# A change to a kernel

A Trainium2 kernel in Tile. Each change is traced through the code before it is run; then its result is given, and at the end why.

## The inputs

The reference program's inputs, by name, type and shape:

~~~text
x: float32 [2, 512, 128]
cond_1024: float32 [2, 128]
ctx_1024: float32 [2, 154, 128]
mask_BxS_bf0: bool [2, 512]
mask_BxS2_bf0: bool [2, 154]
L0_xcond_q_mu: float32 [1, 1, 128]
L0_xcond_q_logsig: float32 [1, 1, 128]
L0_xcond_lnkv_g: float32 [128]
L0_xcond_lnkv_b: float32 [128]
L0_xcond_lnq_g: float32 [128]
L0_xcond_lnq_b: float32 [128]
L0_xcond_lnm_g: float32 [128]
L0_xcond_lnm_b: float32 [128]
L0_xcond_lnp_g: float32 [128]
L0_xcond_lnp_b: float32 [128]
L0_xcond_wk: float32 [128, 128]
L0_xcond_bk: float32 [128]
L0_xcond_wv: float32 [128, 128]
L0_xcond_bv: float32 [128]
L0_xcond_wq: float32 [128, 128]
L0_xcond_bq: float32 [128]
L0_xcond_wu: float32 [128, 128]
L0_xcond_bu: float32 [128]
L0_xcond_w1: float32 [128, 128]
L0_xcond_b1: float32 [128]
L0_xcond_w2: float32 [128, 128]
L0_xcond_b2: float32 [128]
L0_ffn_router_w: float32 [8, 128]
L0_ffn_expert_w1: float32 [8, 512, 128]
L0_ffn_expert_w2: float32 [8, 128, 512]
L1_xcond_ln1_w: float32 [128]
L1_xcond_ln1_b: float32 [128]
L1_xcond_ln2_w: float32 [128]
L1_xcond_ln2_b: float32 [128]
L1_xcond_Wq: float32 [1024, 128]
L1_xcond_Wkv: float32 [2048, 128]
L1_xcond_Wo: float32 [128, 1024]
L1_ffn_gate_W: float32 [8, 128]
L1_ffn_gate_b: float32 [8]
L1_ffn_wi_W: float32 [512, 128]
L1_ffn_wi_b: float32 [512]
L1_ffn_wo_W: float32 [128, 512]
L1_ffn_wo_b: float32 [128]
L1_ffn_lora_A: float32 [8, 4, 128]
L1_ffn_lora_B: float32 [8, 512, 4]
L2_xcond_n1_w: float32 [6, 256, 128]
L2_xcond_n1_b: float32 [6, 256]
L2_xcond_n2_w: float32 [6, 256, 128]
L2_xcond_n2_b: float32 [6, 256]
L2_xcond_n3_w: float32 [6, 256, 128]
L2_xcond_n3_b: float32 [6, 256]
L2_xcond_qkv_w: float32 [6, 384, 128]
L2_xcond_so_w: float32 [6, 128, 128]
L2_xcond_cq_w: float32 [6, 128, 128]
L2_xcond_ck_w: float32 [6, 128, 128]
L2_xcond_cv_w: float32 [6, 128, 128]
L2_xcond_co_w: float32 [6, 128, 128]
L2_xcond_f1_w: float32 [6, 512, 128]
L2_xcond_f1_b: float32 [6, 512]
L2_xcond_f2_w: float32 [6, 128, 512]
L2_xcond_f2_b: float32 [6, 128]
L2_ffn_w_gate: float32 [384, 128]
L2_ffn_w_up: float32 [384, 128]
L2_ffn_w_down: float32 [128, 384]
L3_xcond_n1_w: float32 [6, 256, 128]
L3_xcond_n1_b: float32 [6, 256]
L3_xcond_n2_w: float32 [6, 256, 128]
L3_xcond_n2_b: float32 [6, 256]
L3_xcond_n3_w: float32 [6, 256, 128]
L3_xcond_n3_b: float32 [6, 256]
L3_xcond_qkv_w: float32 [6, 384, 128]
L3_xcond_so_w: float32 [6, 128, 128]
L3_xcond_cq_w: float32 [6, 128, 128]
L3_xcond_ck_w: float32 [6, 128, 128]
L3_xcond_cv_w: float32 [6, 128, 128]
L3_xcond_co_w: float32 [6, 128, 128]
L3_xcond_f1_w: float32 [6, 512, 128]
L3_xcond_f1_b: float32 [6, 512]
L3_xcond_f2_w: float32 [6, 128, 512]
L3_xcond_f2_b: float32 [6, 128]
L3_ffn_gate_query: float32 [16, 128]
L3_ffn_log_temp: float32 []
L3_ffn_w1: float32 [16, 128, 512]
L3_ffn_b1: float32 [16, 512]
L3_ffn_w2: float32 [16, 512, 128]
L3_ffn_b2: float32 [16, 128]
~~~

## The kernel

This version passes the check below. Parts that the changes do not touch are left out, as marked.

~~~python
import math
from contextlib import ExitStack
import concourse.bass as bass
import concourse.tile as tile
from concourse import bass_isa, mybir
from concourse._compat import with_exitstack
from concourse.masks import make_identity
# ... lines 8 to 13 stand in the diff
PSUM = bass.MemoryType.PSUM
P = 128
D = 128
B = 2
S = 512
NT = S // P
T = B * NT
SC = 154
CP = 77
NC = SC // CP
LN_EPS = 1e-5
# ... lines 25 to 33 stand in the diff
COL = {n: i for i, n in enumerate(COLS)}
ROWS = ["q_mu", "q_logsig", "bu", "b2", "lnp_g", "lnp_b", "bv", "cond0", "cond1", "gate_b"]
ROW = {n: i for i, n in enumerate(ROWS)}
LAYER = {}
# ... lines 38 to 50 stand in the diff
class Kernel:
    def __init__(self, ctx, tc, io):
        self.tc, self.nc, self.io = tc, tc.nc, io
        nc = self.nc
        self.big = ctx.enter_context(tc.tile_pool(name="ps_big", bufs=2, space=PSUM))
        self.ms = ctx.enter_context(tc.tile_pool(name="ps_ms", bufs=3, space=PSUM))
        self.av = ctx.enter_context(tc.tile_pool(name="ps_av", bufs=1, space=PSUM))
# ... lines 58 to 64 stand in the diff
            nc.sync.dma_start(self.X[:, b * NT:(b + 1) * NT, :], io["x"][b].rearrange("(n p) d -> p n d", p=P))
        self.ctx_tok = c.tile([CP, B * NC, D], F32, name="ctx_tok")
        nc.scalar.dma_start(self.ctx_tok, io["ctx"].rearrange("b (c p) d -> p (b c) d", p=CP))
        self.cv = c.tile([P, len(COLS)], F32, name="cv")
        nc.scalar.dma_start(self.cv, io["cols"])
        self.rv = c.tile([P, len(ROWS), D], F32, name="rv")
        nc.gpsimd.dma_start(self.rv, io["rows"].partition_broadcast(P))
        self.k = c.tile([P, CONST_W], F32, name="k")
# ... lines 73 to 83 stand in the diff
        return self.cv[:rows, COL[name]:COL[name] + 1]
    def row(self, name, rows=P):
        return self.rv[:rows, ROW[name], :]
    def bank(self, rows=P):
        t = self.ms.tile([P, 512], F32, name="ms")
        return t[:rows]
    def banks(self):
        return self.big.tile([P, 1024], F32, name="big")
    def evac(self, out, in_, which):
        if which:
            self.nc.scalar.copy(out, in_)
        else:
            self.nc.vector.tensor_copy(out, in_)
    def layernorm(self, out, src, rows, n):
# ... lines 98 to 108 left out
        for i in range(n):
            nc.vector.tensor_scalar(out[:rows, i, :], src[:rows, i, :], mv[:rows, i, 0:1], rs[:rows, i:i + 1],
                                    ALU.subtract, ALU.mult)
    def transposed(self, src, n=NT, rows=P):
        ps = self.bank()
        for i in range(n):
            self.nc.tensor.transpose(ps[:, i * rows:(i + 1) * rows], src[:rows, i, :], self.ident[:rows, :rows])
        return ps[:, :n * rows]
    def add_back(self, dst, ps, bias=None, ev=1):
        nc = self.nc
        t = self.ln.tile([P, S], F32, name="back")
        if bias is None:
            self.evac(t, ps, ev)
        else:
            nc.vector.tensor_scalar(t, ps, bias, None, ALU.add)
        pt = self.bank()
# ... lines 125 to 132 stand in the diff
        ps = self.transposed(self.normed(b, src))
        t = self.ln.tile([P, S], F32, name="nrm_t", bufs=3)
        if scale is None:
# ... lines 136 to 139 left out
    def context(self):
        nc, c = self.nc, self.const
        self.ctx_raw_t = c.tile([P, B, SC], F32, name="ctx_raw_t")
        self.ctx_nrm_t = c.tile([P, B, SC], F32, name="ctx_nrm_t")
        ps = self.transposed(self.ctx_tok, B * NC, CP)
        nc.vector.tensor_copy(self.ctx_raw_t.rearrange("p b s -> p (b s)"), ps)
        nrm = self.ln.tile([P, B * NC, D], F32, name="nrm")
# ... lines 147 to 165 stand in the diff
        with self.tc.tile_pool(name="s0", bufs=1) as one, self.tc.tile_pool(name="s0w", bufs=2) as two:
            w = one.tile([P, 6, D], F32, name="w0")
            nc.scalar.dma_start(w, self.io["w0"])
# ... lines 169 to 172 left out
            kT = one.tile([P, B * SC], F32, name="kT")
# ... lines 174 to 180 left out
            nc.vector.tensor_tensor(v, ps[:CP].rearrange("p (i d) -> p i d", d=D),
                                    self.row("bv", CP).unsqueeze(1).to_broadcast([CP, B * NC, D]), ALU.add)
            sig = one.tile([P, D], F32, name="sig")
            nc.scalar.activation(sig, self.row("q_logsig"), AF.Exp)
            def wide(ap):
# ... lines 186 to 192 stand in the diff
                nc.gpsimd.tensor_tensor(cls, self.row("b2"), self.row(f"cond{b}"), ALU.add)
                for it in range(3):
                    snT = self.normed_t(0, slots, self.col("lnq_g"), self.col("lnq_b"))
# ... lines 196 to 199 left out
                    qT = two.tile([P, S], F32, name="qT")
                    nc.scalar.activation(qT, ps, AF.Identity, bias=self.col("bq"))
                    attn = two.tile([CP, NC, S], F32, name="attn")
                    for c in range(NC):
                        at = b * SC + c * CP
# ... lines 205 to 228 left out
                    s1 = two.tile([P, NT, D], F32, name="s1")
# ... lines 230 to 233 left out
                    s1c = two.tile([P, NT, D], F32, name="s1c")
# ... lines 235 to 237 left out
                    hT = two.tile([P, S], F32, name="hT0")
                    nc.scalar.activation(hT, ps, AF.Gelu, bias=self.col("b1"))
                    ps = self.bank()
# ... lines 241 to 247 stand in the diff
    def top_experts(self, pool, sc, n):
        nc = self.nc
        v8 = pool.tile([P, T, 8], F32, name="v8")
        i8 = pool.tile([P, T, 8], U32, name="i8")
# ... lines 252 to 257 left out
    def one_hot(self, out, idx):
        self.nc.vector.tensor_tensor(out, self.k[:, CONST["iota"]][:, 0:8].unsqueeze(1).to_broadcast([P, T, 8]),
                                     idx.unsqueeze(2).to_broadcast([P, T, 8]), ALU.is_equal)
# ... lines 261 to 267 stand in the diff
            nc.vector.tensor_copy(sel, self.ident[:E, :E].unsqueeze(2).to_broadcast([E, E, P]))
            nT = [one.tile([P, S], F32, name=f"nT1{b}") for b in range(B)]
# ... lines 270 to 285 left out
            W = one.tile([P, T, E], F32, name="W1")
# ... lines 287 to 292 left out
            for b in range(B):
                ps = self.bank(E)
                for i in range(NT):
                    nc.tensor.transpose(ps[:, i * P:(i + 1) * P], W[:, b * NT + i, :], self.ident)
# ... lines 297 to 303 stand in the diff
                    for pair in range(FC // 2):
                        ps = self.banks()
                        for j in range(2):
                            f = 2 * pair + j
# ... lines 308 to 322 left out
            for b in range(B):
                pt = self.bank()
# ... lines 325 to 328 left out
    def stage2(self):
        nc, X = self.nc, self.X
        DH = 64
        NK = SC + S
        chunks = [(0, CP), (CP, CP)] + [(SC + i * P, P) for i in range(NT)]
        NCH = len(chunks)
        with self.tc.tile_pool(name="s2", bufs=1) as one, self.tc.tile_pool(name="s2w", bufs=2) as two, \
                self.tc.tile_pool(name="s2p", bufs=3) as three:
            wq = one.tile([P, 1024], F32, name="wq2")
            wkv = one.tile([P, 2048], F32, name="wkv2")
            wo = one.tile([P, 8, D], F32, name="wo2")
# ... lines 340 to 394 left out
                        av = self.av.tile([P, 512], F32, name="av")
# ... lines 396 to 415 left out
                yps = self.av.tile([P, 512], F32, name="av")
# ... lines 417 to 424 left out
    def stage3(self):
        nc, X = self.nc, self.X
        E, R = 8, 4
        ER = E * R
        with self.tc.tile_pool(name="s3", bufs=1) as one, self.tc.tile_pool(name="s3w", bufs=2) as two:
            ga = one.tile([P, E + ER], F32, name="ga3")
            wi = one.tile([P, DFF], F32, name="wi3")
            wo = one.tile([P, DFF], F32, name="wo3")
# ... lines 433 to 454 left out
            for b in range(B):
# ... lines 456 to 460 left out
                hT = two.tile([P, FC, S], F32, name="hT3")
                for f in range(FC):
# ... lines 463 to 465 left out
                    nc.scalar.activation(hT[:, f, :], ps, AF.Relu, bias=self.col(f"wi_b{f}"))
                yps = self.av.tile([P, 512], F32, name="av")
                for f in range(FC):
# ... lines 469 to 636 stand in the diff
        nc.vector.tensor_reduce(m, src, AX.X, ALU.max, apply_absolute_value=True)
        s = pool.tile([P, 1], F32, name=f"qs_{name}")
        nc.gpsimd.partition_all_reduce(s, m, P, bass_isa.ReduceOp.max)
        nc.vector.tensor_scalar(s, s, 1.0 / 32767.0, 1e-12, ALU.mult, ALU.max)
# ... lines 641 to 648 left out
    def stage5(self):
        nc, X = self.nc, self.X
        OC, BL, NB = 3, 32, 36
        with self.tc.tile_pool(name="s5", bufs=1) as one:
# ... lines 653 to 694 left out
            for b in range(B):
                ps = self.bank()
                for o in range(OC):
                    at = (o * B + b) * S
                    nc.tensor.matmul(ps, lhsT=wT[:, 2, o, :], rhs=gate[:, at:at + S], start=o == 0, stop=o == OC - 1)
                self.add_back(X[:, b * NT:(b + 1) * NT, :], ps)
    def stage7(self):
        nc, X, k = self.nc, self.X, self.k
        E, CAP, ITERS = 16, 32, 6
# ... lines 704 to 710 stand in the diff
            nc.scalar.dma_start(b1, self.io["b17"])
            b2 = one.tile([P, 4, D], F32, name="b27")
            for j in range(4):
                nc.gpsimd.dma_start(b2[32 * j:32 * j + 32], self.io["b27"][j].partition_broadcast(32))
# ... lines 715 to 722 left out
            for b in range(B):
                nT = two.tile([P, S], F32, name="nT7")
                self.evac(nT, self.transposed(n7[:, b * NT:(b + 1) * NT, :]), b)
                for i in range(NT):
                    at = i * BE + b * E
                    nc.tensor.matmul(tps[:, at:at + E], lhsT=nT[:, i * P:(i + 1) * P], rhs=gq, start=True, stop=True)
            t0 = two.tile([P, T, E], F32, name="t7")
            nc.vector.tensor_scalar(t0.rearrange("p t e -> p (t e)"), tps[:, :T * E], rt, None, ALU.mult)
            src = t0
            for it in range(ITERS):
                m = self.small.tile([P, T], F32, name="m7")
                s = self.small.tile([P, T], F32, name="s7")
# ... lines 735 to 745 left out
                mr = self.small.tile([P, 1], F32, name="mr7")
# ... lines 747 to 753 left out
                if it < ITERS - 1:
# ... lines 755 to 757 left out
                    src = tps[:, :T * E].rearrange("p (t e) -> p t e", e=E)
# ... lines 759 to 784 left out
            for b in range(B):
# ... lines 786 to 788 left out
                for i in range(NT):
                    at = CONST["iota_p"].start + i
# ... lines 791 to 795 left out
                pt = two.tile([P, 4, S], F32, name="put7")
                for q in range(4):
                    at = b * 4 + q
                    nc.vector.tensor_scalar(pt[:, q, :], iota, cols[:, 0, at:at + 1], cols[:, 1, at:at + 1], ALU.is_equal, ALU.mult)
# ... lines 800 to 806 stand in the diff
                for f in range(FC):
                    nc.tensor.matmul(ps[:, f * 64:(f + 1) * 64], lhsT=w[:, f * P:(f + 1) * P], rhs=rhs, start=True, stop=True)
                hb = two.tile([P, FC, B * CAP], F32, name="hb7")
                nc.vector.tensor_tensor(hb, ps[:, :FC * 64].rearrange("p (f x) -> p f x", f=FC),
                                        b1[:, e, :].unsqueeze(2).to_broadcast([P, FC, B * CAP]), ALU.add)
                hT = two.tile([P, FC, B * CAP], F32, name="hT7")
                nc.scalar.activation(hT, hb, AF.Gelu_apprx_tanh)
                q, j = divmod(e, 4)
                for b in range(B):
                    at = b * S + q * D
# ... lines 817 to 830 left out
def build(ctx: ExitStack, tc: tile.TileContext, io):
    kern = Kernel(ctx, tc, io)
    for b in range(B):
        tc.nc.sync.dma_start(io["out"][b].rearrange("(n p) d -> p n d", p=P), kern.X[:, b * NT:(b + 1) * NT, :])
def _layers(np, pre, inp):
    def g(name):
# ... lines 837 to 847 stand in the diff
    out[:, CONST["iota"]] = np.arange(512, dtype=np.float32)
    out[:, CONST["iota_p"]] = np.arange(P, dtype=np.float32)[:, None] + P * np.arange(NT, dtype=np.float32)
# ... lines 850 to 859 stand in the diff
        return np.asarray(inp[name])
    def chunks(a):
# ... lines 862 to 868 stand in the diff
    cols |= {f"wi_b{f}": g("L1_ffn_wi_b")[f * P:(f + 1) * P] for f in range(FC)}
    cols |= {"wo_b": g("L1_ffn_wo_b"), "cond0": cond[0], "cond1": cond[1]}
    rows = {n: g(f"L0_xcond_{n}").reshape(D) for n in ("q_mu", "q_logsig", "bu", "b2", "lnp_g", "lnp_b", "bv")}
    gate_b = g("L1_ffn_gate_b")
    rows |= {"cond0": cond[0], "cond1": cond[1], "gate_b": np.concatenate([gate_b, np.zeros(D - 8, np.float32)])}
# ... lines 874 to 881 stand in the diff
        "w0": np.stack([g(f"L0_xcond_{n}") for n in ("wk", "wv", "wq", "wu", "w1", "w2")], 1),
        "router": g("L0_ffn_router_w").T,
        "w1": np.concatenate([g("L0_ffn_expert_w1").transpose(0, 2, 1), chunks(g("L0_ffn_expert_w2").transpose(0, 2, 1))], 2),
        "wq2": g("L1_xcond_Wq").T,
        "wkv2": g("L1_xcond_Wkv").T,
        "wo2": chunks(g("L1_xcond_Wo").T).reshape(P, 8, D),
        "ga3": np.concatenate([g("L1_ffn_gate_W").T, g("L1_ffn_lora_A").reshape(32, D).T], 1),
        "wi3": g("L1_ffn_wi_W").T,
# ... lines 890 to 895 stand in the diff
        "gq7": g("L3_ffn_gate_query").T,
        "b17": g("L3_ffn_b1").reshape(16, FC, P).transpose(2, 0, 1),
        "b27": g("L3_ffn_b2").reshape(4, 4, D).transpose(1, 0, 2),
        "log_temp": g("L3_ffn_log_temp").reshape(1, 1),
# ... lines 900 to 902 left out
def kernel(**inputs):
# ... lines 904 to 907 left out
    arrays, io = {}, {}
    for name, a in _arrays(np, inputs).items():
        arrays[f"in_{name}"] = a
        io[name] = nc.dram_tensor(f"in_{name}", a.shape, mybir.dt.from_np(a.dtype), kind="ExternalInput").ap()
    io["out"] = nc.dram_tensor("out_x", (B, S, D), F32, kind="ExternalOutput").ap()
# ... lines 913 to 916 left out
~~~

## The check

Each version is built for the chip and then run in the instruction-level simulator with its race detector on. The run must end, and the outputs must be finite and agree with the reference within bounds. A version can fail by a data race, a semaphore race, a deadlock, NaN or inf, wrong values, a read of memory that it has not written, or a refusal by the build. The simulator fills memory that was never written with NaN and refuses most reads of bytes that still belong to an earlier tile. Tile gives a tile its slot at its first write; tiles of one tag take their slots in the order in which the code first writes them, while other ready work may be reordered; a deadlock over slots is found when the kernel is built. The race detector takes semaphore waits and drains, with what follows from them, as order. Queue order serves between TensorE's matmuls and transposes, except in the row-tile case below; on another engine it does not order a compute instruction's write after an earlier compute instruction's read, whatever the distance. It also counts as data races, when nothing orders them, two engines on one PSUM bank and 32-partition quadrant, reads included; two matmuls from different row tiles of one tiling mode into one bank and quadrant; and two Pool instructions in which different Q7 cores both read or both write the same 16 partitions, the cores being counted from each operand's start partition. A wait on an engine's compute instruction covers its earlier compute instructions. Most reads of SBUF or PSUM bytes last written under another tensor's name are refused, padding included.

## Change 1, to the kernel above

~~~diff
--- before.py
+++ after.py
@@ -8,6 +8,7 @@
 F32 = mybir.dt.float32
 U32 = mybir.dt.uint32
 U8 = mybir.dt.uint8
+BF16 = mybir.dt.bfloat16
 AF = mybir.ActivationFunctionType
 ALU = mybir.AluOpType
 AX = mybir.AxisListType
@@ -25,9 +26,23 @@
 MAGIC = 12582912.0
 NEG = -1e30
 STAGES = range(8)
-NL, H, HD, HG = 6, 16, 8, 4
+NL, H, HD = 6, 16, 8
 DFF = 512
 FC = DFF // P
+NL_RUN = NL
+LAG = 2
+P_BUFS = 5
+OFFSET = 75.0
+PAIRS = H // 2
+TERMS_Q = (0, 0, 0, 1, 1, 2)
+TERMS_K = (0, 1, 2, 0, 1, 0)
+ROW_NEG = 16 * len(TERMS_Q)
+ROW_MAX = ROW_NEG + 2
+ROW_ZERO = ROW_MAX + 6
+ROWS_ALL = ROW_ZERO + 2
+CXP, NCX = 103, 3
+CX = [(c * CXP, min(CXP, 2 * SC - c * CXP)) for c in range(NCX)]
+CX_HEADS = ((0, 0), (1, 0), (1, 1), (2, 1))
 COLS = ["lnkv_g", "lnkv_b", "lnq_g", "lnq_b", "lnm_g", "lnm_b", "bk", "bq", "b1",
         "ln1_w", "ln1_b", "ln2_w", "ln2_b", "wo_b", "wi_b0", "wi_b1", "wi_b2", "wi_b3",
         "cond0", "cond1"]
@@ -38,13 +53,13 @@
 _at = 0
 for _n, _w in (("n1", 256), ("n2", 256), ("n3", 256), ("q", 128), ("k", 128), ("v", 128), ("so", 128),
                ("cq", 128), ("ck", 128), ("cv", 128), ("co", 128), ("f1", 512), ("f2", 512),
-               ("nb", 6), ("f1b", 4), ("f2b", 1)):
+               ("qs", 128), ("ks", 128), ("cqs", 128), ("cks", 128), ("nb", 6), ("f1b", 4)):
     LAYER[_n] = slice(_at, _at + _w)
     _at += _w
 LAYER_W = _at
 CONST = {}
 _at = 0
-for _n, _w in (("iota", 512), ("iota_p", NT), ("cos", NT * 4), ("sin", NT * 4), ("cos_c", NC * 4), ("sin_c", NC * 4)):
+for _n, _w in (("iota", 512), ("iota_p", NT), ("cos", S), ("sin", S), ("cx", 6)):
     CONST[_n] = slice(_at, _at + _w)
     _at += _w
 CONST_W = _at
@@ -58,7 +73,7 @@
         self.const = ctx.enter_context(tc.tile_pool(name="const", bufs=1))
         self.ln = ctx.enter_context(tc.tile_pool(name="ln", bufs=2))
         self.small = ctx.enter_context(tc.tile_pool(name="small", bufs=4))
-        self.expert = ctx.enter_context(tc.tile_pool(name="expert", bufs=3))
+        self.att = ctx.enter_context(tc.tile_pool(name="att", bufs=1))
         c = self.const
         self.X = c.tile([P, T, D], F32, name="X")
         for b in range(B):
@@ -73,11 +88,15 @@
         nc.sync.dma_start(self.k, io["consts"])
         self.ident = c.tile([P, P], F32, name="ident")
         make_identity(nc, self.ident)
+        self.ident_b = c.tile([P, P], BF16, name="ident_b")
+        nc.vector.tensor_copy(self.ident_b, self.ident)
+        self.cos, self.sin = self.k[:, CONST["cos"]], self.k[:, CONST["sin"]]
         self.ones = c.tile([P, P], F32, name="ones")
         nc.gpsimd.memset(self.ones, 1.0)
         self.mhalf = c.tile([P, T], F32, name="mhalf")
         nc.gpsimd.memset(self.mhalf, -0.5)
         self.context()
+        self.attention_setup()
         for stage in [getattr(self,f"stage{i}") for i in STAGES]:
             stage()
     def col(self, name, rows=P):
@@ -125,8 +144,8 @@
         for i in range(NT):
             nc.tensor.transpose(pt[:, i * P:(i + 1) * P], t[:, i * P:(i + 1) * P], self.ident)
         nc.vector.tensor_tensor(dst, dst, pt.rearrange("p (n d) -> p n d", d=D), ALU.add)
-    def normed(self, b, src, name="nrm"):
-        t = self.ln.tile([P, NT, D], F32, name=name)
+    def normed(self, b, src, name="nrm", pool=None):
+        t = (pool or self.ln).tile([P, NT, D], F32, name=name)
         self.layernorm(t, src[:, b * NT:(b + 1) * NT, :], P, NT)
         return t
     def normed_t(self, b, src, scale=None, bias=None):
@@ -147,19 +166,9 @@
         self.layernorm(nrm, self.ctx_tok, CP, B * NC)
         ps = self.transposed(nrm, B * NC, CP)
         nc.vector.tensor_copy(self.ctx_nrm_t.rearrange("p b s -> p (b s)"), ps)
-        self.mneg = c.tile([P, T], F32, name="mneg")
-        self.mneg_c = c.tile([CP, B * NC], F32, name="mneg_c")
-        self.mbias = c.tile([P, T], F32, name="mbias")
-        self.mbias_c = c.tile([CP, B * NC], F32, name="mbias_c")
-        for src, neg, bias, rows, n in ((self.io["mask"], self.mneg, self.mbias, P, T),
-                                        (self.io["mask_c"], self.mneg_c, self.mbias_c, CP, B * NC)):
-            w = self.small.tile([P, T // 4], U32, name="mask_w")
-            nc.sync.dma_start(w[:rows, :n // 4], src)
-            u = w.bitcast(U8)
-            f = self.small.tile([P, T], F32, name="mask_f")
-            nc.vector.tensor_copy(f[:rows, :n], u[:rows, :n])
-            nc.vector.tensor_scalar(neg, f[:rows, :n], NEG, None, ALU.mult)
-            nc.vector.tensor_scalar(bias, f[:rows, :n], -3e38, None, ALU.mult)
+        self.ctx_two = c.tile([P, B, 2 * SC], F32, name="ctx_two")
+        for x in range(2):
+            nc.vector.tensor_copy(self.ctx_two[:, :, x * SC:(x + 1) * SC], self.ctx_raw_t)
     def stage0(self):
         nc, X = self.nc, self.X
         scale = math.sqrt(D)
@@ -186,7 +195,7 @@
                 return ap.unsqueeze(1).to_broadcast([P, NT, D])
             for b in range(B):
                 tok = slice(b * NT, (b + 1) * NT)
-                slots = self.normed(b, X, name=f"slots{b}")
+                slots = self.normed(b, X, f"slots{b}", two)
                 nc.vector.tensor_tensor(slots, slots, wide(sig), ALU.mult)
                 nc.vector.tensor_tensor(slots, slots, wide(self.row("q_mu")), ALU.add)
                 cls = one.tile([P, D], F32, name=f"cls{b}")
@@ -241,7 +250,7 @@
                     for i in range(NT):
                         nc.tensor.matmul(ps[:, i * D:(i + 1) * D], lhsT=hT[:, i * P:(i + 1) * P], rhs=w2, start=True, stop=True)
                     nc.vector.tensor_tensor(s1c, ps.rearrange("p (n d) -> p n d", d=D), s1c, ALU.add)
-                    slots = self.normed(0, s1c, name=f"slots{b}")
+                    slots = self.normed(0, s1c, f"slots{b}", two)
                     nc.vector.tensor_tensor(slots, slots, wide(self.row("lnp_g")), ALU.mult)
                     nc.vector.tensor_tensor(slots, slots, wide(self.row("lnp_b")), ALU.add)
                 nc.vector.tensor_tensor(X[:, tok, :], X[:, tok, :], slots, ALU.add)
@@ -261,7 +270,8 @@
     def stage1(self):
         nc, X = self.nc, self.X
         E = 8
-        with self.tc.tile_pool(name="s1", bufs=1) as one, self.tc.tile_pool(name="s1w", bufs=2) as two:
+        with self.tc.tile_pool(name="s1", bufs=1) as one, self.tc.tile_pool(name="s1w", bufs=2) as two, \
+                self.tc.tile_pool(name="s1e", bufs=3) as three:
             rw = one.tile([P, E], F32, name="rw")
             nc.scalar.dma_start(rw, self.io["router"])
             sel = one.tile([E, E, P], F32, name="sel")
@@ -297,7 +307,7 @@
                 nc.vector.tensor_copy(wT[:, b, :], ps)
             acc = one.tile([P, B, S], F32, name="acc1")
             for e in range(E):
-                w = self.expert.tile([P, 1024], F32, name="ew")
+                w = three.tile([P, 1024], F32, name="ew")
                 nc.sync.dma_start(w, self.io["w1"][e])
                 for b in range(B):
                     hT = two.tile([P, FC, S], F32, name="hT1")
@@ -469,168 +479,291 @@
                     nc.tensor.matmul(yps, lhsT=wo[:, f * P:(f + 1) * P], rhs=hT[:, f, :], start=f == 0, stop=f == FC - 1)
                 self.add_back(X[:, b * NT:(b + 1) * NT, :], yps, bias=self.col("wo_b"))
     def stage4(self):
-        self.transformer(self.io["layers2"])
+        self.transformer(self.io["layers2"], self.io["f2b2"])
     def stage6(self):
-        self.transformer(self.io["layers3"])
-    def rope(self, pool, dst, ps, cos, sin, rows, n):
+        self.transformer(self.io["layers3"], self.io["f2b3"])
+    def attention_setup(self):
+        with self.tc.tile_pool(name="att0", bufs=1) as pool:
+            self.stacks(pool)
+    def stacks(self, t0):
+        nc, c = self.nc, self.att
+        self.qs, self.ks, self.kc = [], [], []
+        ones = t0.tile([3, PAIRS, S], BF16, name="st_ones")
+        nc.vector.memset(ones, 1.0)
+        mw = t0.tile([PAIRS, (B * S) // 4], U32, name="mask_w")
+        mcw = t0.tile([PAIRS, (B * SC) // 4], U32, name="mask_cw")
+        nc.sync.dma_start(mw, self.io["mask"].partition_broadcast(PAIRS))
+        nc.sync.dma_start(mcw, self.io["mask_c"].partition_broadcast(PAIRS))
+        rows = []
+        for name, w, n in (("m", mw, B * S), ("mc", mcw, B * SC)):
+            f = t0.tile([PAIRS, n], F32, name=f"mask_f{name}")
+            nc.vector.tensor_copy(f, w.bitcast(U8))
+            two = []
+            for i, v in enumerate((NEG, -3e38)):
+                t = t0.tile([PAIRS, n], BF16, name=f"mask_{name}{i}")
+                nc.vector.tensor_scalar(t, f, v, None, ALU.mult)
+                two.append(t)
+            rows.append(two)
+        for b in range(B):
+            q = c.tile([ROWS_ALL, PAIRS, S], BF16, name=f"qs{b}")
+            k = c.tile([ROWS_ALL, PAIRS, 2, S], BF16, name=f"ks{b}")
+            kc = c.tile([ROWS_ALL, PAIRS, 2, SC], BF16, name=f"kc{b}")
+            nc.vector.memset(q, 1.0)
+            for t, n, (neg, zero) in ((k, S, rows[0]), (kc, SC, rows[1])):
+                nc.gpsimd.memset(t, 0.0)
+                for j in range(2):
+                    nc.sync.dma_start(t[ROW_MAX + j:ROW_MAX + 6:2, :, j, :], ones[:, :, :n])
+                    for r, m in ((ROW_NEG, neg), (ROW_ZERO, zero)):
+                        nc.sync.dma_start(t[r + j:r + j + 1, :, j, :], m[:, b * n:(b + 1) * n])
+            self.qs.append(q), self.ks.append(k), self.kc.append(kc)
+    def parts(self, pool, name, src, n):
         nc = self.nc
-        x = ps.rearrange("p (n g f) -> p n g f", n=n, f=4)
-        a = pool.tile([P, NT, 2 * H, 4], F32, name="rope_a")[:rows, :n]
-        s = pool.tile([P, NT, 2 * H, 4], F32, name="rope_s")[:rows, :n]
-        nc.vector.tensor_tensor(a, x, cos.unsqueeze(2).to_broadcast([rows, n, 2 * H, 4]), ALU.mult)
-        nc.vector.tensor_tensor(s, x, sin.unsqueeze(2).to_broadcast([rows, n, 2 * H, 4]), ALU.mult)
-        a, s = (t.rearrange("p n (h two) f -> p n h two f", two=2) for t in (a, s))
-        nc.gpsimd.tensor_tensor(dst[:, :, :, 0:4], a[:, :, :, 0, :], s[:, :, :, 1, :], ALU.subtract)
-        nc.gpsimd.tensor_tensor(dst[:, :, :, 4:8], a[:, :, :, 1, :], s[:, :, :, 0, :], ALU.add)
-    def attend(self, pools, Y, b, qT, kT, vp, keys, nk, bias, wo, mp):
+        t = pool.tile([P, 3, n], BF16, name=f"{name}_p")
+        r = pool.tile([P, n], F32, name=f"{name}_r", bufs=1)
+        nc.scalar.copy(t[:, 0, :], src)
+        nc.gpsimd.tensor_tensor(r, src, t[:, 0, :], ALU.subtract)
+        nc.scalar.copy(t[:, 1, :], r)
+        nc.gpsimd.tensor_tensor(t[:, 2, :], r, t[:, 1, :], ALU.subtract)
+        return t
+    def rope(self, pool, name, x, turned, n):
+        nc = self.nc
+        a = pool.tile([P, n], F32, name=f"{name}_a")
+        s = pool.tile([P, n], F32, name=f"{name}_s", bufs=1)
+        nc.vector.tensor_tensor(a, x, self.cos[:, :n], ALU.mult)
+        nc.vector.tensor_tensor(s, turned, self.sin[:, :n], ALU.mult)
+        nc.gpsimd.tensor_tensor(a, a, s, ALU.add)
+        return a
+    def stack_q(self, b, p):
+        for t, i in enumerate(TERMS_Q):
+            self.nc.sync.dma_start(self.qs[b][16 * t:16 * t + 16], p[:, i, :])
+    def stack_k(self, dst, p, at, n):
+        for t, i in enumerate(TERMS_K):
+            for j in range(2):
+                r = 16 * t + 8 * j
+                self.nc.sync.dma_start(dst[r:r + 8, :, j, :], p[64 * j:64 * j + 64, i, at:at + n])
+    def put_max(self, pool, b, nm, half):
+        nc = self.nc
+        G = PAIRS // 2
+        mp = pool.tile([P, NT, 3, 2, G], BF16, name="mp")
+        r = pool.tile([P, 2, G, NT], F32, name="mr")
+        dst = [mp[:, :, p].rearrange("q i j g -> q (j g) i") for p in range(3)]
+        nmf, rf = (t.rearrange("q j g i -> q (j g) i") for t in (nm, r))
+        nc.vector.tensor_copy(dst[0], nmf)
+        nc.vector.tensor_tensor(rf, nmf, dst[0], ALU.subtract)
+        nc.vector.tensor_copy(dst[1], rf)
+        nc.vector.tensor_tensor(dst[2], rf, dst[1], ALU.subtract)
+        ps = self.ms.tile([P, 1024], BF16, name="ms")[:6 * G, :S]
+        for i in range(NT):
+            nc.tensor.transpose(ps[:, i * P:(i + 1) * P], mp[:, i].rearrange("q p j g -> q (p j g)"), self.ident_b)
+        t = pool.tile([6 * G, S], BF16, name="mT")
+        nc.vector.tensor_copy(t, ps)
+        nc.sync.dma_start(self.qs[b][ROW_MAX:ROW_MAX + 6, half * G:half * G + G, :], t)
+    def attend(self, pools, Y, b, ks, vp, cross, wo):
         nc, two, three = self.nc, *pools
-        R = HD + HG + 1
-        rows, nch = keys
-        for g in range(HG):
-            for j in range(4):
-                r = slice(32 * j, 32 * j + R)
-                out = mp[:, :, 32 * j + HD + g]
-                if nk == S:
-                    for i in range(NT):
-                        ps = self.bank()
-                        nc.tensor.matmul(ps, lhsT=qT[r, g, i * P:(i + 1) * P], rhs=kT[r, g, :], start=True, stop=True)
-                        nc.vector.tensor_reduce(out[:, i:i + 1], ps, AX.X, ALU.max, negate=True)
+        qs = self.qs[b]
+        G = PAIRS // 2
+        scale = 1.0 / math.sqrt(HD)
+        nch = NCX if cross else NT
+        steps = [(quad, c) for quad in range(2 if cross else 4) for c in range(nch)]
+        a = two.tile([P, NT, PAIRS, 2, HD], F32, name="a")
+        exps, avs_of = {}, {}
+        def maxima(half):
+            nm = two.tile([P, 2, G, NT], F32, name="nm")
+            for gg in range(G):
+                g = half * G + gg
+                for i in range(NT):
+                    lq = qs[:ROW_MAX, g, i * P:(i + 1) * P]
+                    if cross:
+                        ps = self.bank()[:, :2 * SC]
+                        nc.tensor.matmul(ps, lhsT=lq, rhs=ks[:ROW_MAX, g].rearrange("r j s -> r (j s)"), start=True, stop=True)
+                        nc.vector.tensor_reduce(nm[:, :, gg, i], ps.rearrange("p (j s) -> p j s", j=2), AX.X, ALU.max, negate=True)
+                        yield 0.4
+                    else:
+                        for j in range(2):
+                            ps = self.bank()
+                            nc.tensor.matmul(ps, lhsT=lq, rhs=ks[:ROW_MAX, g, j, :], start=True, stop=True)
+                            nc.vector.tensor_reduce(nm[:, j, gg, i:i + 1], ps, AX.X, ALU.max, negate=True)
+                            yield 0.6
+            self.put_max(two, b, nm, half)
+        def scores(quad, c):
+            ps = [self.banks(), self.banks()]
+            for u in range(4):
+                if cross:
+                    g, n = 4 * quad + u, CX[c][1]
+                    lk = ks[:, g].rearrange("r j s -> r (j s)")[:, CX[c][0]:CX[c][0] + n]
                 else:
-                    for x in range(2):
-                        ps = self.bank()
-                        for i in range(2):
-                            t = 2 * x + i
-                            nc.tensor.matmul(ps[:, i * nk:(i + 1) * nk], lhsT=qT[r, g, t * P:(t + 1) * P], rhs=kT[r, g, :], start=True, stop=True)
-                        nc.vector.tensor_reduce(out[:, 2 * x:2 * x + 2], ps[:, :2 * nk].rearrange("p (i k) -> p i k", k=nk),
-                                                AX.X, ALU.max, negate=True)
-        ps = self.transposed(mp)
-        for g in range(HG):
-            nc.vector.tensor_tensor(qT[:, g, :], qT[:, g, :], ps, ALU.add)
-        a = two.tile([P, NT, H * HD], F32, name="a")
-        for g in range(HG):
-            av = self.av.tile([P, 512], F32, name="av")
-            for c in range(nch):
-                for pair in range(2):
-                    ps = self.banks()
-                    for x in range(2):
-                        r = slice(32 * (2 * pair + x), 32 * (2 * pair + x) + R)
-                        nc.tensor.matmul(ps[:rows, x * S:(x + 1) * S], lhsT=kT[r, g, c * rows:(c + 1) * rows], rhs=qT[r, g, :],
-                                         start=True, stop=True)
-                    p = three.tile([P, 2, S], F32, name="p")
-                    nc.scalar.activation(p[:rows].rearrange("p x s -> p (x s)"), ps[:rows], AF.Exp,
-                                         bias=bias[:rows, b * nch + c:b * nch + c + 1], scale=1.0 / math.sqrt(HD))
-                    for x in range(2):
-                        j = 2 * pair + x
-                        nc.tensor.matmul(av[32 * j:32 * j + 32], lhsT=vp[:rows, c, 4 * g + j, :], rhs=p[:rows, x, :],
-                                         start=c == 0, stop=c == nch - 1)
+                    g, n = 2 * quad + u // 2, P
+                    lk = ks[:, g, u % 2, c * P:(c + 1) * P]
+                nc.tensor.matmul(ps[u // 2][:n, (u % 2) * S:(u % 2 + 1) * S], lhsT=lk, rhs=qs[:, g, :], start=True, stop=True)
+            pt = []
+            for x in range(2):
+                p = three.tile([P, 2, S], F32, name="p")
+                nc.scalar.activation(p[:n].rearrange("p x s -> p (x s)"), ps[x][:n], AF.Exp, scale=scale)
+                pt.append(p)
+            exps[quad, c] = pt, n
+        def values(quad, c):
+            if c == 0:
+                avs_of[quad] = self.av.tile([P, 512], F32, name="av")
+            av = avs_of[quad]
+            pt, n = exps.pop((quad, c))
+            for u in range(4):
+                nc.tensor.matmul(av[32 * u:32 * u + 32], lhsT=vp[:n, c, 4 * quad + u, :], rhs=pt[u // 2][:n, u % 2, :],
+                                 start=c == 0, stop=c == nch - 1)
+            if c < nch - 1:
+                return
             avs = two.tile([P, S], F32, name="avs")
-            self.evac(avs, av, g % 2)
+            nc.scalar.copy(avs, av)
             ps = self.bank()
             for i in range(NT):
                 nc.tensor.transpose(ps[:, i * P:(i + 1) * P], avs[:, i * P:(i + 1) * P], self.ident)
-            tok = ps.rearrange("p (i j d) -> p i j d", j=4, d=32)
-            rec = self.small.tile([P, NT, 4], F32, name="rec")
-            nc.vector.reciprocal(rec, tok[:, :, :, HD])
-            nc.vector.tensor_tensor(a[:, :, 32 * g:32 * g + 32].rearrange("p i (j d) -> p i j d", d=HD), tok[:, :, :, :HD],
-                                    rec.unsqueeze(3).to_broadcast([P, NT, 4, HD]), ALU.mult)
+            tok = ps.rearrange("p (i u d) -> p i u d", u=4, d=32)
+            rec = self.small.tile([P, NT, 4, 2], F32, name="rec")
+            if cross:
+                for j in range(2):
+                    nc.vector.reciprocal(rec[:, :, :, j], tok[:, :, :, 9 * j + HD])
+                for j in range(2):
+                    nc.vector.tensor_tensor(a[:, :, 4 * quad:4 * quad + 4, j, :], tok[:, :, :, 9 * j:9 * j + HD],
+                                            rec[:, :, :, j].unsqueeze(3).to_broadcast([P, NT, 4, HD]), ALU.mult)
+            else:
+                nc.vector.reciprocal(rec[:, :, :, 0], tok[:, :, :, HD])
+                nc.vector.tensor_tensor(a[:, :, 2 * quad:2 * quad + 2].rearrange("p i g j d -> p i (g j) d"), tok[:, :, :, :HD],
+                                        rec[:, :, :, 0].unsqueeze(3).to_broadcast([P, NT, 4, HD]), ALU.mult)
+        for half in range(2):
+            yield from maxima(half)
+        for n in range(len(steps) + LAG):
+            if n < len(steps):
+                scores(*steps[n])
+            if n >= LAG:
+                values(*steps[n - LAG])
+            yield 2.1
         aT = two.tile([P, S], F32, name="aT")
-        self.evac(aT, self.transposed(a), 1)
+        self.evac(aT, self.transposed(a.rearrange("p i g j d -> p i (g j d)")), 1)
+        yield 1.0
         ps = self.bank()
         for i in range(NT):
             nc.tensor.matmul(ps[:, i * D:(i + 1) * D], lhsT=aT[:, i * P:(i + 1) * P], rhs=wo, start=True, stop=True)
         nc.vector.tensor_tensor(Y, Y, ps.rearrange("p (n d) -> p n d", d=D), ALU.add)
-    def transformer(self, layers):
-        nc, X, k = self.nc, self.X, self.k
-        cos = k[:, CONST["cos"]].rearrange("p (n f) -> p n f", f=4)
-        sin = k[:, CONST["sin"]].rearrange("p (n f) -> p n f", f=4)
-        cos_c = k[:CP, CONST["cos_c"]].rearrange("p (n f) -> p n f", f=4)
-        sin_c = k[:CP, CONST["sin_c"]].rearrange("p (n f) -> p n f", f=4)
+        yield 1.5
+    def transformer(self, layers, f2b):
+        nc, X = self.nc, self.X
         with self.tc.tile_pool(name="tf1", bufs=1) as one, self.tc.tile_pool(name="tf2", bufs=2) as two, \
-                self.tc.tile_pool(name="tf3", bufs=3) as three:
+                self.tc.tile_pool(name="tf3", bufs=P_BUFS) as three:
             Y = one.tile([P, T, D], F32, name="Y")
-            qp = one.tile([P, NT, H, 32], F32, name="qp")
-            kp = one.tile([P, NT, H, 32], F32, name="kp")
-            kcp = one.tile([CP, NC, H, 32], F32, name="kcp")
-            nc.gpsimd.memset(qp, 0.0)
-            nc.vector.memset(qp[:, :, :, HD + HG:HD + HG + 1], 1.0)
-            for t, n in ((kp, NT), (kcp, NC)):
-                nc.gpsimd.memset(t, 0.0)
-                for i in range(n):
-                    for g in range(HG):
-                        nc.vector.memset(t[:, i, 4 * g:4 * g + 4, HD + g:HD + g + 1], 1.0)
-            vp, vcp, mp = [], [], []
+            bias2 = one.tile([P, NL, D], F32, name="bias2")
+            nc.sync.dma_start(bias2, f2b.partition_broadcast(P))
+            vp, vcp = [], []
             for b in range(B):
                 vv = one.tile([P, NT, H, 32], F32, name=f"vp{b}")
-                vc = one.tile([CP, NC, H, 32], F32, name=f"vcp{b}")
+                vc = one.tile([CXP, NCX, PAIRS, 32], F32, name=f"vcp{b}")
                 for t in (vv, vc):
                     nc.gpsimd.memset(t, 0.0)
-                    nc.vector.memset(t[:, :, :, HD:HD + 1], 1.0)
-                m = one.tile([P, NT, P], F32, name=f"mp{b}")
-                nc.gpsimd.memset(m, 0.0)
-                vp.append(vv), vcp.append(vc), mp.append(m)
+                nc.vector.memset(vv[:, :, :, HD:HD + 1], 1.0)
+                for c, j in CX_HEADS:
+                    nc.vector.tensor_copy(vc[:, c, :, 9 * j + HD:9 * j + HD + 1],
+                                          self.k[:CXP, CONST["cx"]][:, 2 * c + j:2 * c + j + 1].unsqueeze(2).to_broadcast([CXP, PAIRS, 1]))
+                vp.append(vv), vcp.append(vc)
                 self.layernorm(Y[:, b * NT:(b + 1) * NT, :], X[:, b * NT:(b + 1) * NT, :], P, NT)
-            def masked(t, neg, b, rows, n):
-                nc.vector.tensor_copy(t[:, :, :, HD + HG], neg[:, b * n:(b + 1) * n].unsqueeze(2).to_broadcast([rows, n, H]))
-            def padded_t(src, rows, n, name):
-                t = two.tile([P, HG, n * rows], F32, name=name)
-                for g in range(HG):
-                    ps = self.transposed(src[:, :, 4 * g:4 * g + 4, :].rearrange("p n h d -> p n (h d)"), n, rows)
-                    self.evac(t[:, g, :], ps, g % 2)
-                return t
-            def project(src, w, rows, n):
-                ps = self.bank(rows)
+            def across(w, x, n=S):
+                ps = self.bank()[:, :n]
+                nc.tensor.matmul(ps, lhsT=w, rhs=x, start=True, stop=True)
+                return ps
+            def along(src, w, n):
+                ps = self.bank()
                 for i in range(n):
-                    nc.tensor.matmul(ps[:, i * D:(i + 1) * D], lhsT=src[:, i * rows:(i + 1) * rows], rhs=w, start=True, stop=True)
-                return ps[:, :n * D]
-            for l in range(NL):
+                    nc.tensor.matmul(ps[:, i * D:(i + 1) * D], lhsT=src[:, i * P:(i + 1) * P], rhs=w, start=True, stop=True)
+                return ps
+            held = {}
+            def weights(l):
+                if l in held:
+                    return
                 w = two.tile([P, LAYER_W], F32, name="lw")
                 nc.sync.dma_start(w, layers[l])
-                def W(name):
-                    return w[:, LAYER[name]]
                 ps = self.bank()
                 for n in range(6):
                     nc.tensor.matmul(ps[:, n * B:(n + 1) * B], lhsT=w[:, n * P:(n + 1) * P],
                                      rhs=self.cv[:, COL["cond0"]:COL["cond1"] + 1], start=True, stop=True)
                 gb = two.tile([P, 6, B], F32, name="gb")
                 nc.vector.tensor_tensor(gb, ps[:, :6 * B].rearrange("p (n b) -> p n b", b=B),
-                                        W("nb").unsqueeze(2).to_broadcast([P, 6, B]), ALU.add)
+                                        w[:, LAYER["nb"]].unsqueeze(2).to_broadcast([P, 6, B]), ALU.add)
                 nc.vector.tensor_scalar(gb[:, 0:6:2, :], gb[:, 0:6:2, :], 1.0, None, ALU.add)
-                for b in range(B):
-                    Yb = Y[:, b * NT:(b + 1) * NT, :]
+                held[l] = w, gb
+            def context(b, l):
+                w = held[l][0]
+                W = {n: w[:, at] for n, at in LAYER.items()}
+                x = self.ctx_raw_t[:, b, :]
+                k = self.rope(one, "kc", across(W["ck"], x, SC), across(W["cks"], x, SC), SC)
+                yield 2.0
+                self.stack_k(self.kc[b], self.parts(one, "kc", k, SC), 0, SC)
+                yield 1.0
+                ps = self.bank(CXP)
+                for c, (at, n) in enumerate(CX):
+                    nc.tensor.matmul(ps[:n, c * D:(c + 1) * D], lhsT=self.ctx_two[:, b, at:at + n], rhs=W["cv"], start=True, stop=True)
+                for c, j in CX_HEADS:
+                    n = CX[c][1]
+                    nc.scalar.activation(vcp[b][:n, c, :, 9 * j:9 * j + HD],
+                                         ps[:n, c * D:(c + 1) * D].rearrange("p (g j d) -> p j g d", j=2, d=HD)[:, j],
+                                         AF.Copy, scale=self.k[:n, CONST["cx"]][:, 2 * c + j:2 * c + j + 1])
+                yield 1.0
+            def stream(b):
+                Yb = Y[:, b * NT:(b + 1) * NT, :]
+                weights(0)
+                yield from context(b, 0)
+                for l in range(NL_RUN):
+                    w, gb = held[l]
+                    W = {n: w[:, at] for n, at in LAYER.items()}
                     def adaln(n):
                         return self.normed_t(b, Y, gb[:, 2 * n, b:b + 1], gb[:, 2 * n + 1, b:b + 1])
-                    def heads(ps, n):
-                        return ps.rearrange("p (n h d) -> p n h d", n=n, d=HD)
-                    cT = self.ctx_raw_t[:, b, :]
-                    masked(kcp, self.mneg_c, b, CP, NC)
-                    self.rope(two, kcp, project(cT, W("ck"), CP, NC), cos_c, sin_c, CP, NC)
-                    nc.scalar.copy(vcp[b][:, :, :, :HD], heads(project(cT, W("cv"), CP, NC), NC))
-                    kcT = padded_t(kcp, CP, NC, "kcT")
                     xn = adaln(0)
-                    self.rope(two, qp, project(xn, W("q"), P, NT), cos, sin, P, NT)
-                    masked(kp, self.mneg, b, P, NT)
-                    self.rope(two, kp, project(xn, W("k"), P, NT), cos, sin, P, NT)
-                    nc.scalar.copy(vp[b][:, :, :, :HD], heads(project(xn, W("v"), P, NT), NT))
-                    qT = padded_t(qp, P, NT, "qT")
-                    kT = padded_t(kp, P, NT, "kT")
-                    self.attend((two, three), Yb, b, qT, kT, vp[b], (P, NT), S, self.mbias, W("so"), mp[b])
+                    yield 5.0
+                    q = self.rope(two, "q", across(W["k"], xn), across(W["ks"], xn), S)
+                    yield 2.0
+                    self.stack_k(self.ks[b], self.parts(two, "q", q, S), 0, S)
+                    yield 2.0
+                    q = self.rope(two, "q", across(W["q"], xn), across(W["qs"], xn), S)
+                    yield 2.0
+                    self.stack_q(b, self.parts(two, "q", q, S))
+                    yield 2.0
+                    nc.scalar.copy(vp[b][:, :, :, :HD], along(xn, W["v"], NT).rearrange("p (n h d) -> p n h d", n=NT, d=HD))
+                    yield 5.0
+                    yield from self.attend((two, three), Yb, b, self.ks[b], vp[b], False, W["so"])
                     xn = adaln(1)
-                    self.rope(two, qp, project(xn, W("cq"), P, NT), cos, sin, P, NT)
-                    qT = padded_t(qp, P, NT, "qT")
-                    self.attend((two, three), Yb, b, qT, kcT, vcp[b], (CP, NC), SC, self.mbias_c, W("co"), mp[b])
+                    yield 5.0
+                    q = self.rope(two, "q", across(W["cq"], xn), across(W["cqs"], xn), S)
+                    yield 2.0
+                    self.stack_q(b, self.parts(two, "q", q, S))
+                    yield 6.0
+                    yield from self.attend((two, three), Yb, b, self.kc[b], vcp[b], True, W["co"])
+                    if l + 1 < NL_RUN:
+                        weights(l + 1)
+                        yield from context(b, l + 1)
                     xn = adaln(2)
-                    hT = one.tile([P, FC, S], F32, name="hT")
+                    nc.gpsimd.tensor_tensor(Yb, Yb, bias2[:, l, :].unsqueeze(1).to_broadcast([P, NT, D]), ALU.add)
+                    yield 5.0
+                    hT = two.tile([P, FC, S], F32, name="hT", bufs=1)
                     for f in range(FC):
-                        ps = self.bank()
-                        nc.tensor.matmul(ps, lhsT=W("f1")[:, f * P:(f + 1) * P], rhs=xn, start=True, stop=True)
-                        nc.scalar.activation(hT[:, f, :], ps, AF.Gelu, bias=W("f1b")[:, f:f + 1])
+                        ps = across(W["f1"][:, f * P:(f + 1) * P], xn)
+                        nc.scalar.activation(hT[:, f, :], ps, AF.Gelu, bias=W["f1b"][:, f:f + 1])
+                        yield 1.0
                     ps = self.bank()
-                    for f in range(FC):
-                        nc.tensor.matmul(ps, lhsT=W("f2")[:, f * P:(f + 1) * P], rhs=hT[:, f, :], start=f == 0, stop=f == FC - 1)
-                    self.add_back(Yb, ps, bias=W("f2b"))
+                    for i in range(NT):
+                        for f in range(FC):
+                            nc.tensor.matmul(ps[:, i * D:(i + 1) * D], lhsT=hT[:, f, i * P:(i + 1) * P], rhs=W["f2"][:, f * P:(f + 1) * P],
+                                             start=f == 0, stop=f == FC - 1)
+                        yield 1.0
+                    nc.vector.tensor_tensor(Yb, Yb, ps.rearrange("p (n d) -> p n d", d=D), ALU.add)
+                    yield 0.6
+            self.interleave([(0.0, stream(0)), (OFFSET, stream(1))])
             for b in range(B):
                 tok = slice(b * NT, (b + 1) * NT)
                 nc.vector.tensor_tensor(X[:, tok, :], X[:, tok, :], Y[:, tok, :], ALU.add)
+    def interleave(self, streams):
+        clock = [[at, i, s] for i, (at, s) in enumerate(streams)]
+        while clock:
+            first = min(clock, key=lambda c: c[:2])
+            try:
+                first[0] += next(first[2])
+            except StopIteration:
+                clock.remove(first)
     def quant_scale(self, pool, src, name):
         nc = self.nc
         m = self.small.tile([P, 1], F32, name="qs_m")
@@ -704,7 +837,8 @@
         BE = B * E
         EC = E * CAP
         iota = k[:, CONST["iota"]]
-        with self.tc.tile_pool(name="s7", bufs=1) as one, self.tc.tile_pool(name="s7w", bufs=2) as two:
+        with self.tc.tile_pool(name="s7", bufs=1) as one, self.tc.tile_pool(name="s7w", bufs=2) as two, \
+                self.tc.tile_pool(name="s7e", bufs=3) as three:
             gq = one.tile([P, E], F32, name="gq7")
             nc.scalar.dma_start(gq, self.io["gq7"])
             b1 = one.tile([P, E, FC], F32, name="b17")
@@ -800,7 +934,7 @@
                 put.append(pt)
             eo = self.banks()
             for e in range(E):
-                w = self.expert.tile([P, 1024], F32, name="ew")
+                w = three.tile([P, 1024], F32, name="ew")
                 nc.sync.dma_start(w, self.io["w7"][e])
                 ps = self.bank()
                 rhs = xin[:, e].rearrange("p b c -> p (b c)")
@@ -837,11 +971,16 @@
         return np.asarray(inp[f"{pre}_xcond_{name}"])
     def t(a):
         return a.transpose(0, 2, 1)
+    def qk(name, at=0, turn=False):
+        a = g(name)[:, at:at + D].reshape(NL, PAIRS, 2, 2, HD // 2, D)
+        a = a[:, :, :, ::-1] if turn else a
+        return t(a.reshape(NL, PAIRS, 2 * HD, D).transpose(0, 2, 1, 3).reshape(NL, D, D))
     nb = [g(n).reshape(NL, 2, P) for n in ("n1_b", "n2_b", "n3_b")]
-    parts = [t(g("n1_w")), t(g("n2_w")), t(g("n3_w")), t(g("qkv_w")), t(g("so_w")), t(g("cq_w")), t(g("ck_w")),
-             t(g("cv_w")), t(g("co_w")), t(g("f1_w")),
+    parts = [t(g("n1_w")), t(g("n2_w")), t(g("n3_w")), qk("qkv_w"), qk("qkv_w", D), t(g("qkv_w")[:, 2 * D:]), t(g("so_w")),
+             qk("cq_w"), qk("ck_w"), t(g("cv_w")), t(g("co_w")), t(g("f1_w")),
              t(g("f2_w")).reshape(NL, FC, P, D).transpose(0, 2, 1, 3).reshape(NL, P, DFF),
-             t(np.concatenate(nb, 1)), t(g("f1_b").reshape(NL, FC, P)), g("f2_b").reshape(NL, D, 1)]
+             qk("qkv_w", 0, True), qk("qkv_w", D, True), qk("cq_w", 0, True), qk("ck_w", 0, True),
+             t(np.concatenate(nb, 1)), t(g("f1_b").reshape(NL, FC, P))]
     return np.concatenate(parts, 2)
 def _constants(np):
     out = np.zeros((P, CONST_W), np.float32)
@@ -850,10 +989,13 @@
     half = HD // 2
     inv = (1.0 / np.float32(10000.0) ** (np.arange(half, dtype=np.float32) / np.float32(half))).astype(np.float32)
     ang = (np.arange(S, dtype=np.float32)[:, None] * inv).astype(np.float32).astype(np.float64)
-    for name, f in (("cos", np.cos), ("sin", np.sin)):
-        tab = f(ang).astype(np.float32)
-        out[:, CONST[name]] = tab.reshape(NT, P, half).transpose(1, 0, 2).reshape(P, NT * half)
-        out[:CP, CONST[name + "_c"]] = tab[:SC].reshape(NC, CP, half).transpose(1, 0, 2).reshape(CP, NC * half)
+    d = np.arange(D) // PAIRS % HD
+    out[:, CONST["cos"]] = np.cos(ang).astype(np.float32).T[d % half]
+    out[:, CONST["sin"]] = np.sin(ang).astype(np.float32).T[d % half] * np.where(d < half, -1, 1).astype(np.float32)[:, None]
+    for c, (at, n) in enumerate(CX):
+        key = at + np.arange(n)
+        for j in range(2):
+            out[:n, CONST["cx"].start + 2 * c + j] = key // SC == j
     return out
 def _arrays(np, inp):
     def g(name):
@@ -862,7 +1004,7 @@
         *lead, f, n = a.shape
         return np.swapaxes(a.reshape(*lead, f // P, P, n), -3, -2).reshape(*lead, P, f // P * n)
     def flags(a):
-        return np.ascontiguousarray(a.transpose(2, 0, 1).reshape(a.shape[2], -1)).view(np.uint32)
+        return np.ascontiguousarray(a).view(np.uint8).reshape(-1).view(np.uint32)
     cond = g("cond_1024")
     cols = {n: g(f"L0_xcond_{n}") for n in ("lnkv_g", "lnkv_b", "lnq_g", "lnq_b", "lnm_g", "lnm_b", "bk", "bq", "b1")}
     cols |= {n: g(f"L1_xcond_{n}") for n in ("ln1_w", "ln1_b", "ln2_w", "ln2_b")}
@@ -874,8 +1016,8 @@
     a = {
         "x": g("x"),
         "ctx": g("ctx_1024"),
-        "mask": flags(g("mask_BxS_bf0").reshape(B, NT, P)),
-        "mask_c": flags(g("mask_BxS2_bf0").reshape(B, NC, CP)),
+        "mask": flags(g("mask_BxS_bf0")),
+        "mask_c": flags(g("mask_BxS2_bf0")),
         "cols": np.stack([cols[n] for n in COLS], 1),
         "rows": np.stack([rows[n] for n in ROWS], 0),
         "consts": _constants(np),
@@ -890,6 +1032,8 @@
         "wo3": chunks(g("L1_ffn_wo_W").T),
         "lb3": g("L1_ffn_lora_B").transpose(0, 2, 1).reshape(32, DFF),
         "layers2": _layers(np, "L2", inp),
+        "f2b2": g("L2_xcond_f2_b"),
+        "f2b3": g("L3_xcond_f2_b"),
         "layers3": _layers(np, "L3", inp),
         "w5": np.concatenate([*(g(f"L2_ffn_{n}").reshape(3, P, D).transpose(1, 0, 2).reshape(P, 12, 32) for n in ("w_gate", "w_up")),
                               g("L2_ffn_w_down").reshape(P, 12, 32)], 1),
~~~

### Trace

1. Hunks in order.
- Constants: `BF16`, `LAG` 2, `P_BUFS` 5, `OFFSET` 75; `ROW_NEG` 96, `ROW_MAX` 98, `ROW_ZERO` 104, `ROWS_ALL` 106; `CX` = (0,103), (103,103), (206,102).
- `LAYER` gains four 128-wide blocks and loses `f2b`: 3338 columns. `CONST_W` = 512+4+512+512+6 = 1546.
- Pool `expert` goes; persistent pool `att` comes.
- `ident_b`, `attention_setup`.
- `normed` takes a pool; `slots{b}` move from `ln` to `s0w`.
- Mask tiles go; `ctx_two` comes.
- `ew` moves to `s1e` and `s7e`.
- New `stacks`, `parts`, `rope`, `stack_q`, `stack_k`, `put_max`, `attend`, `transformer`, `interleave`; PSUM tags `ms` (3), `big` (2), `av` (1).
- Host: `qk` layout, cos/sin tables, `cx`, flat masks, `f2b2`/`f2b3`.

2. Is the stacked layout consistent? `qk` puts feature r·8+g on the partition, with r = 8j+d and g the pair. `stack_q` copies `p[:, i, :]` [128,512] into `qs[b][16*t:16*t+16]` [16,8,512], so source partition r·8+g lands at row r, pair g. `stack_k` copies `p[64*j:64*j+64]` into rows 16t+8j..+8 of slot j; t=5, j=1 ends at row 95. The other head's rows of slot j keep the `memset(t, 0.0)`. The terms (0,0),(0,1),(0,2),(1,0),(1,1),(2,0) are the six largest products. `d = np.arange(D) // PAIRS % HD` fits, and the sign −1 for d<4 reproduces the old x1·cos − x2·sin. The layouts agree.

3. Extra rows. `q` is set wholly to 1.0 and `k`, `kc` wholly to 0.0, so all 106 rows are written under their own names. `put_max` sends `t` [24,512], ordered (p j g), to rows 98+2p+j, and `t[ROW_MAX + j:ROW_MAX + 6:2, :, j, :]` holds ones at rows 98+j, 100+j, 102+j of slot j. `maxima` reads only `:ROW_MAX`, so it includes the −1e30 row and excludes old maxima. −3e38 − 1e30 stays finite in fp32. Each head subtracts its own maximum.

4. PSUM operands. The bf16 `ms` tile is 1024×2 = 2048 bytes, one bank. Four transposes write [24,128] at even offsets, and `tensor_copy(t, ps)` reads exactly [:24,:512]. In `context`, c=2 writes `ps[:102]` and the copy for (2,1) reads `ps[:102]`. Every matmul operand in `attend` starts at partition 0 (K = 98, 106, 128, 103 or 102), so no second row tile appears. The four `av` groups lie in four quadrants, each with `start=c == 0`. The `f2` groups share one bank but are written one after another, i=0 finishing f=3 before i=1 starts. GpSimd touches only SBUF tiles. Whether the builder accepts `AF.Copy` with a pointer `scale`, or DMAs between [1,8,n] and [8,n], the Trainium skill does not say.

5. Head order. Self: g = 2·quad + u//2, j = u%2 gives head 4·quad+u, matching `vp[:n, c, 4 * quad + u, :]`; quad 3, u 3 is head 15. Cross: `vcp` is indexed by pair, columns 9j..9j+7 hold values scaled by `cx` and column 9j+8 holds `cx`. Chunk 1 (keys 103..205) splits at 154 between the heads, and `CX_HEADS` lists both. `a` flattens as (g j d), the order `wo` expects.

6. Can two streams deadlock on `av` (1 slot) and `p` (5 slots)? One layer lasts 18 + 78.7 + 13 + 32.1 + 4 + 13.6 = 159.4. Relative to a layer of stream 0, its self steps run 56.4–94.2 and its cross steps 122.5–139.3. Stream 1 has self steps at 131.4–169.2 and cross steps at 38.1–54.9 of the next layer. The one overlap, written A for stream 0 and B for stream 1: A4 130.9, B0 131.4, A5 133.0, B1 133.5, A6 135.1, B2 135.6, A7 137.2. A's last `av` is first written at A5, B's first at B2. The `p` order is A3 A3 A4 A4 B0 B0 A5 A5 B1 B1. B0 pins two slots until A releases `av`; A3 and A4 are freed by `values(1,0)` and `values(1,1)`, so A5 obtains its two. Six `p` tiles are wanted at once with `LAG` 2, and the sixth needs the `values` call written after it, which is ready work. No cycle is found.

7. Other tags across yields. `lw` and `gb` (2 slots): layer l is read by stream 1 until 234.4, and `weights(l+2)` comes at 301.2. `hT` (1 slot) is used at about 151–159 and 226–234. The `f2` bank pins one `ms` slot of three while the other stream needs one at a quad end. `a` and `nm` have one live tile per stream. These fit their slots.

8. SBUF per partition during `transformer`, in bytes, unpadded.
- `att`: 2 × (8192 + 16384 + 4928) = 59008.
- `const`: X 4096, ctx_tok 2048, cv 80, rv 5120, k 6184, ident 512, ident_b 256, ones 512, mhalf 32, ctx_raw_t 1232, ctx_nrm_t 1232, ctx_two 2464 = 23768.
- `ln`: back 2×2048, nrm 2×2048, nrm_t 3×2048 = 14336.
- `tf1`: Y 4096, bias2 3072, vp 16384, vcp 6144, kc_a/kc_s/kc_r 1848, kc_p 924 = 32468.
- `tf2`: lw 26704, gb 96, q_a 4096, q_s 2048, q_p 6144, q_r 2048, a 4096, nm 256, mp 384, mr 256, mT 2048, avs 4096, aT 4096, hT 8192 = 64560.
- `tf3`: 5 × 4096 = 20480.

The total is 59008 + 23768 + 14336 + 32468 + 64560 + 20480 = 214620.

9. Does it fit? The Trainium skill, "SBUF — State Buffer", gives 224 KiB active per partition less a 16 KiB descriptor scratch, about 208 KiB: 229376 − 16384 = 212992. The sum is over by 1628 bytes. Pool `small` adds at least rec 4×128, m7 and s7 4×32 each: 768 more, so 2396 over before padding. The tiles of `layernorm` are in lines left out and can only add. Tiles on fewer partitions (`mT`, `vcp`, `att`) still take their bytes across all partitions. All these pools are open together: `const`, `ln`, `small`, `att` through `ctx.enter_context`, and `tf1`–`tf3` in one `with`. The removal of `expert` and `slots{b}` is already counted. The transformer's pools do not fit beside the persistent ones.

10. Remaining places. `att0` needs about 19 KiB and closes before stage 0. Totals for stages 0–3, 5 and 7 cannot be formed, as their tiles are left out. The `bias2` add follows `adaln(2)`, whose read of `Y` Tile orders before it. PSUM is unchanged at 4+3+1 = 8 banks.

11. Weighing. Layout, head order and masks trace correctly, and no slot cycle was found in the overlap window, though it is tight. The space overrun does not depend on schedule and is met at build, before any run. The margin is about 2.4 KiB against a limit that the skill gives as approximate, which leaves some chance of a pass. The forecast is a refusal for lack of SBUF when the stage 4 pools are placed; a slot deadlock ranks a distant second.

Verdict before the run: the build refuses it (chance of passing: 24 in 100).

### Result

The version was refused by the build.

~~~text
ValueError: Not enough space for pool "tf3" with 20 kb per partition, max_allocated=0 in MemoryType.SB. There was 15.03125 kb per partition left
  Pool allocated at kernel.py:650
  line 1058, in kernel: build(tc, io)
~~~

## Trying a fix

Steps 8 and 9 found this. Pool `tf3` asks 20 KiB, 15.03125 remain: 5088 bytes short. Dropping second slots of `q_p` (3072), `avs` (2048) and `mT` (1024) frees 6144. Those tiles live across no yield, so `P_BUFS` and `LAG` can stay.

~~~diff
--- before.py
+++ after.py
@@ -519,5 +519,5 @@
     def parts(self, pool, name, src, n):
         nc = self.nc
-        t = pool.tile([P, 3, n], BF16, name=f"{name}_p")
+        t = pool.tile([P, 3, n], BF16, name=f"{name}_p", bufs=1)
         r = pool.tile([P, n], F32, name=f"{name}_r", bufs=1)
         nc.scalar.copy(t[:, 0, :], src)
@@ -556,5 +556,5 @@
         for i in range(NT):
             nc.tensor.transpose(ps[:, i * P:(i + 1) * P], mp[:, i].rearrange("q p j g -> q (p j g)"), self.ident_b)
-        t = pool.tile([6 * G, S], BF16, name="mT")
+        t = pool.tile([6 * G, S], BF16, name="mT", bufs=1)
         nc.vector.tensor_copy(t, ps)
         nc.sync.dma_start(self.qs[b][ROW_MAX:ROW_MAX + 6, half * G:half * G + G, :], t)
@@ -612,5 +612,5 @@
             if c < nch - 1:
                 return
-            avs = two.tile([P, S], F32, name="avs")
+            avs = two.tile([P, S], F32, name="avs", bufs=1)
             nc.scalar.copy(avs, av)
             ps = self.bank()
~~~

The cut of 6144 bytes exceeds the 5088 missing and leaves 1056. Each single slot is written and has its last reader issued before the generator yields, so the other stream cannot cross it and no new slot cycle should arise. What remains open is hidden behind the refusal: the tight order of `p` and `av`, and stages 5 and 7, whose tiles are left out, beside the persistent `att`. A pass is likelier than not. Chance of passing: 66 in 100.

The patched version passed the check.

The run confirms that the space fits and that the kernel passes; the patched version was not run on a chip. The patch cures the fault. It gives up the second slots of `q_p`, `avs` and `mT`, so a new tile of each tag waits for the last one's readers. No run tested a cut alone; `q_p` and `avs` free 5120 bytes, enough by arithmetic. The second `back` slot of `ln` was another place, but it holds only 2048 of the 5088 bytes (not run).

## Why change 1 failed

The rule that decides: a pool must fit, with every slot of every tag, in the SBUF that the pools open around it leave. The Trainium skill, "SBUF — State Buffer", gives about 208 KiB usable per partition. Before the change `tf3` had `bufs=3`, 12288 bytes of `p`, and the persistent pool was `expert`, also 12288, where `att` now holds 59008. `P_BUFS = 4` alone would stay 992 bytes short (not run).

On a chip. The build refuses this version, so no program exists and nothing reaches a chip.

The trace in hindsight. Steps 8 and 9 decided it; their sums recount correctly. The overrun of 2396 bytes was a lower bound, as step 9 said, and the true shortfall was larger, which settles the doubt about the margin in step 11.

The patched version bears out more. It keeps `LAG = 2`, `P_BUFS = 5` and the `av` tiles, and it built and ran, so the finding of no slot cycle in steps 6 and 7 holds there, with fewer slots for three tags. The builder took the `AF.Copy` with a pointer `scale` and the DMAs that step 4 left open, and the stages that step 10 could not total fit.

To carry over. When a change adds a pool or a tag, enlarges a tile or raises `bufs`, add up bytes × slots for every tag of all pools open together and compare with about 208 KiB per partition. Treat an unpadded sum of printed tiles as a lower bound.
